# A change to a kernel

A Trainium2 kernel in raw Bass. Each change is traced through the code before it is run; then its result is given, and at the end why.

## The inputs

The reference program's inputs, by name, type and shape:

~~~text
L0_attn_x: float32 [16, 512, 128]
L0_attn_Wq: float32 [128, 128]
L0_attn_bq: float32 [128]
L0_attn_Wk: float32 [128, 128]
L0_attn_bk: float32 [128]
L0_attn_Wv: float32 [128, 128]
L0_attn_bv: float32 [128]
L0_attn_Wo: float32 [128, 128]
L0_attn_bo: float32 [128]
L0_ffn_shared_up: float32 [2, 64, 128]
L0_ffn_shared_down: float32 [2, 128, 64]
L0_ffn_routed_up: float32 [16, 64, 128]
L0_ffn_routed_down: float32 [16, 128, 64]
L0_ffn_router_w: float32 [16, 128]
L1_attn_qw: float16 [128, 128]
L1_attn_kw: float16 [128, 128]
L1_attn_vw: float16 [128, 128]
L1_attn_ow: float16 [128, 128]
L1_ffn_router_w: float32 [128, 8]
L1_ffn_router_b: float32 [8]
L1_ffn_w1: float32 [8, 128, 1024]
L1_ffn_w2: float32 [8, 512, 128]
~~~

## The kernel

This version passes the check below. Parts that the changes do not touch are left out, as marked.

~~~python
from contextlib import ExitStack
import numpy as np
import concourse.bass as bass
from concourse import mybir
ALU = mybir.AluOpType
ACT = mybir.ActivationFunctionType
F32 = mybir.dt.float32
F16 = mybir.dt.float16
BF16 = mybir.dt.bfloat16
I32 = mybir.dt.int32
U32 = mybir.dt.uint32
AX_X = mybir.AxisListType.X
P = 128
B, L, D = 16, 512, 128
NT = L // P
H, HD = 16, 8
G = H // 4
MROW = 4 * HD
NR0, TOPK, ED = 16, 4, 64
NC = 1 + NR0 * ED // P
KVW = 2 * D + 1 + NR0
E1, F1 = 8, 512
FC = F1 // P
CAP = B * L + P
NTILE = B * NT + E1
U = 4
LAG, AHEAD = 0, 0
NTAB = LAG + NTILE + AHEAD
EPS = 1e-5
EPS_Z = 1e-4
BIG = 256.0
NSENT = 4
K_ID, K_NEG, K_BD, K_TRI, K_ONE, K_SINB, K_COSB, K_RC, K_RS, K_W, K_SC, K_E, K_J = range(13)
WIDTHS = [P, P, P, P, P, L, L, L, L, 1, 2 * NT, 3 * E1 + 1, NTAB]
KO = np.concatenate([[0], np.cumsum(WIDTHS)]).astype(int)
# ... lines 36 to 38 left out
    def put(k, v):
        t[:, KO[k]:KO[k + 1]] = v
# ... lines 41 to 59 left out
class Flow:
    def __init__(self, nc, plan):
        self.nc, self.plan, self.seen = nc, plan, {}
        self.base, self.n, self.sems, self.events = {}, {}, {}, {}
        self.loop, self.turn, self.turns = None, None, 1
    def sem(self, name, handle, credit):
        self.sems[name], self.base[name], self.n[name] = handle, credit, 0
        if credit:
            self.nc.sync.nop().then_inc(handle, credit)
    def mark(self, ins, name, sem, by=1):
        ins.then_inc(self.sems[sem], by)
        self.n[sem] += by
        self.events[name] = (sem, self.loop, self.base[sem] + self.n[sem])
        if self.loop:
            self.seen[(self.loop, name)] = (sem, self.n[sem])
    def value(self, name):
        maybe, name = name.startswith("?"), name.lstrip("?")
        if self.loop:
            if name in self.events and self.events[name][1] == self.loop:
                return (*self.events[name][::2], True)
            if (self.loop, name) in self.plan:
                sem, k = self.plan[(self.loop, name)]
                return sem, self.base[sem] - self.plan[(self.loop, "total", sem)] + k, True
        if name not in self.events:
            assert not self.plan or maybe, name
            return None, 0, False
        return (*self.events[name][::2], False)
    def wait(self, eng, *names):
        most = {}
        for name in filter(None, names):
            sem, const, turns = self.value(name)
            if sem and (sem not in most or most[sem] < (turns, const)):
                most[sem] = turns, const
        for i, (sem, (turns, const)) in enumerate(most.items()):
            if i and eng is self.nc.sync:
                eng.sem_inc(self.junk, 1)
            step = self.plan.get((self.loop, "total", sem), 1)
            eng.wait_ge(self.sems[sem], self.turn * step + const if turns else const)
    def all(self, eng, *sems):
        for s in sems:
            eng.wait_ge(self.sems[s], self.base[s] + self.n[s])
    def enter(self, loop, turn, turns):
        for s in self.n:
            self.base[s] += self.n[s]
            self.n[s] = 0
        self.loop, self.turn, self.turns = loop, turn, turns
    def leave(self):
        for s in self.n:
            self.seen[(self.loop, "total", s)] = self.n[s]
            rest = (self.turns - 1) * self.n[s]
            self.events = {k: (es, None, v + rest) if es == s and lo == self.loop else (es, lo, v)
                           for k, (es, lo, v) in self.events.items()}
            self.base[s] += self.turns * self.n[s]
            self.n[s] = 0
        self.loop = None
def program(nc, io, plan):
# ... lines 116 to 118 left out
    with ctx:
        where = [ctx]
        def sb(name, shape, dt=F32):
            return where[-1].enter_context(nc.sbuf_tensor(name, shape, dt))
        def sem(name, credit=1024):
            fl.sem(name, ctx.enter_context(nc.semaphore("s_" + name)), credit)
        junk = ctx.enter_context(nc.semaphore("s_junk"))
# ... lines 126 to 131 left out
        for s in ("scatter", "gather0", "gather1"):
            sem(s, 0)
        def alone(eng):
            eng.sem_inc(junk, 1)
        M, W = fl.mark, fl.wait
        X = sb("X", [P, B * NT, D])
        kc = sb("kc", [P, int(KO[-1])])
        base = sb("base", [P, E1])
# ... lines 140 to 142 left out
        def k(i):
            return kc[:, int(KO[i]):int(KO[i + 1])]
# ... lines 145 to 163 left out
        identb = sb("identb", [P, P], BF16)
        identh = sb("identh", [P, P], F16)
        negb = sb("negb", [P, P], BF16)
# ... lines 167 to 169 left out
        st = sb("st", [P, NT, 6])
# ... lines 171 to 177 left out
        qs = share[:, NT * KVW + 2 * L:NT * KVW + 4 * L].rearrange("p (s l) -> p s l", s=2)
        gates = share[:, :].rearrange("p (c l) -> p c l", c=NC - 1)
        qT = sb("qT", [P, L])
        kvm = sb("kvm", [P, 2, D])
        dm = sb("dm", [P, 2, D])
        den = sb("den", [P, L])
        at0 = sb("at0", [P, L])
        sm = sb("sm", [P, 3, NT])
        e0 = sb("e0", [P, NT, NR0])
        px = sb("px", [P, NT, NR0 + NSENT])
        top = sb("top", [P, NT, 8])
        rest = sb("rest", [P, NT, NR0 + NSENT])
        gate = sb("gate", [P, NT, NR0])
        gT = sb("gT", [NR0, L])
        hid = sb("hid", [P, NC, L])
        yT = sb("yT", [P, L])
        xh = sb("xh", [P, L], F16)
        xl = sb("xl", [P, L], F16)
        ra = sb("ra", [P, L])
        rb = sb("rb", [P, L])
        rq = sb("rq", [P, L])
        qkh = sb("qkh", [P, 2, L], F16)
        qkl = sb("qkl", [P, 2, L], F16)
        lg1 = sb("lg1", [P, NT, E1])
        s1 = sb("s1", [P, 5, NT])
# ... lines 203 to 207 left out
        slotu = sb("slotu", [P, NT], U32)
        qp = [even[:, 0], sb("qp1", [P, H, L], F16)]
        kp = [even[:, 1], sb("kp1", [P, H, L], F16)]
        vp = [sb(f"vp{i}", [P, NT, H, HD + 1]) for i in range(2)]
        nm = sb("nm", [P, 2, NT, 4])
        mt = sb("mt", [P, 2, NT, 4, 2], F16)
        mrow = sb("mrow", [8, 2, L], F16)
        pt = sb("pt", [P, 4, L])
        rsum = sb("rsum", [P, NT, 4])
        merged = sb("merged", [P, NT, H, HD])
        mT = sb("mT", [P, L])
        PS = ctx.enter_context(nc.psum_tensor("PS", [P, 8, L], F32))
        S0, ST0, PV0, WK0 = 0, 2, 4, 6
        x_d = io["x"].rearrange("b (t p) d -> p b t d", p=P)
        out_d = io["out"].rearrange("b (t p) d -> p b t d", p=P)
        relay = {n: nc.dram_tensor("relay_" + n, [H, 4, HD, L], F16, kind="Internal").ap() for n in "qk"}
        gate_d = nc.dram_tensor("gate_rows", [NR0, L], F32, kind="Internal").ap()
        xs_d = nc.dram_tensor("xs", [(E1 + 1) * CAP, D], F32, kind="Internal").ap()
        ys_d = nc.dram_tensor("ys", [(LAG + NTILE) * P, D], F32, kind="Internal").ap()
# ... lines 227 to 233 left out
        for e in (pe, act, dve, pool):
            W(e, "weights", "x")
        M(sp.dma_start(X[:, NT:, :], x_d[:, 1:].rearrange("p b t d -> p (b t) d")), "all x", "rest in", 16)
        act.copy(identb[:, :], ident)
        act.copy(identh[:, :], ident)
        act.copy(negb[:, :], k(K_NEG))
        act.copy(trib[:, :], k(K_TRI))
        act.copy(oneb[:, :], k(K_ONE))
        M(act.copy(wo1[:, :], o16[:, :]), "casts", "act")
        pool.memset(neghalf[:, :], -0.5)
        pool.memset(zeros[:, :], 0.0)
        pool.memset(px[:, :, NR0:], -1.0)
        M(pool.memset(vp[0][:, :, :, HD:], 1.0), "fills", "pool")
        M(pool.memset(vp[1][:, :, :, HD:], 1.0), "fills", "pool")
        M(dve.tensor_copy(base[:, :], kc[:, int(KO[K_E]):int(KO[K_E]) + E1]), "base", "dve")
        for i in range(2):
            for n, tile in (("q", qp[i]), ("k", kp[i])):
                M(dve.memset(tile[:, :, :].rearrange("p h l -> p (h l)").bitcast(F32), 0.0), f"{n} zero {i}", "dve")
            W(act, f"k zero {i}")
            M(act.copy(kp[i][MROW:MROW + 2, :, :].rearrange("p h l -> p (h l)"),
                       kc[MROW:MROW + 2, int(KO[K_W]):int(KO[K_W]) + 1].to_broadcast([2, H * L])), "k ones", "act")
        for e in (pe, act, dve, pool, sp):
            W(e, "casts", "fills", "base", "k ones", "q zero 1")
        ring = [0, "?none", "?none", None]
        def bank(hold=False):
            i = 1 - ring[3] if ring[3] is not None else ring[0]
            ring[0] = 1 - i
            if hold:
                ring[3] = i
            return i, ring[1 + i], PS[:, WK0 + i, :]
        def norm(n, xt, *free):
            alone(dve)
            for t in range(NT):
                m = dve.bn_stats(st[:, t, :], xt[:, t, :])
            M(m, n + "stats", "dve")
            W(dve, n + "stats")
            alone(dve)
            for t in range(NT):
                m = dve.bn_aggr(mv[:, t, :], st[:, t, :])
            M(m, n + "mean", "dve")
            W(pool, n + "mean")
            alone(pool)
            M(pool.tensor_scalar(ve[:, :], mv[:, :, 1], EPS, None, ALU.add), n + "var", "pool")
            W(pool, n + "var")
            M(pool.tensor_tensor(rstd[:, :], ve[:, :], neghalf[:, :], ALU.pow), n + "rstd", "pool")
            yield
            W(dve, n + "rstd", *free)
            for t in range(NT):
                m = dve.tensor_scalar(xn[:, t, :], xt[:, t, :], mv[:, t, 0:1], rstd[:, t:t + 1],
                                      ALU.subtract, ALU.mult)
            M(m, n + "xn", "dve")
            yield
        def softmax(n, src, width, ex, out):
            M(dve.tensor_reduce(sm[:, 0, :], src, AX_X, ALU.max), n + "mx", "dve")
            W(dve, n + "mx")
            M(dve.tensor_tensor(ex, src, sm[:, 0, :].unsqueeze(2).to_broadcast([P, NT, width]), ALU.subtract),
              n + "sub", "dve")
            W(act, n + "sub")
            M(act.activation(ex, ex, ACT.Exp), n + "exp", "act")
            yield
            W(dve, n + "exp")
            M(dve.tensor_reduce(sm[:, 1, :], ex, AX_X, ALU.add), n + "sum", "dve")
            W(dve, n + "sum")
            M(dve.reciprocal(sm[:, 2, :], sm[:, 1, :]), n + "rs", "dve")
            W(dve, n + "rs")
            M(dve.tensor_tensor(out, ex, sm[:, 2, :].unsqueeze(2).to_broadcast([P, NT, width]), ALU.mult),
              n + "p", "dve")
            W(dve, n + "p")
        def turn(n, src, free):
            i, used, ps = bank()
            W(pe, free, used)
            for t in range(NT):
                m = pe.transpose(ps[:, t * P:(t + 1) * P], src(t), ident)
            M(m, n, "pe")
            return i, ps
        def first_part(b, par):
            xt = X[:, bass.ds(b * NT, NT), :]
            yield from norm("0 ", xt, "?0 xnT mm", "?1 xnT mm", "?sorted")
            i, ps = turn("0 xnT mm", lambda t: xn[:, t, :], "0 xn")
            W(act, "0 xnT mm", "?logits mm")
            M(act.copy(xnT[:, :], ps), "0 xnT", "act")
            ring[1 + i] = "0 xnT"
            yield
            for t in range(NT):
                i, used, ps = bank()
                W(pe, "0 xnT", used)
                M(pe.matmul(ps[:, 0:KVW], xnT[:, t * P:(t + 1) * P], wkv[:, :], start=True, stop=True),
                  f"kvr mm {t}", "pe")
                W(dve, f"kvr mm {t}", "?gated all")
# ... lines 323 to 342 left out
            for s in range(2):
                for t in range(NT):
                    m = pe.matmul(ps[:, s * 256:s * 256 + D + 1], ks[:, t, s, :], kvr[:, t, D:2 * D + 1],
                                  start=(t == 0), stop=(t == NT - 1))
            M(m, "kv mm", "pe")
            W(dve, "kv mm", "?attn mm")
            for s in range(2):
                dve.tensor_tensor(kvm[:, s, :], ps[:, s * 256:s * 256 + D], k(K_BD), ALU.mult)
                m = dve.tensor_scalar(dm[:, s, :], k(K_BD), ps[:, s * 256 + D:s * 256 + D + 1], None, ALU.mult)
            M(m, "kv", "dve")
            ring[1 + i] = "kv"
            yield
            yield from softmax("r0 ", kvr[:, :, 2 * D + 1:], NR0, e0[:, :, :], px[:, :, 0:NR0])
            i, used, ps = bank()
            j, used2, ps2 = bank()
            W(pe, "kv", "q sin cos", used, used2)
            for s in range(2):
                pe.matmul(ps, kvm[:, s, :], qs[:, s, :], start=(s == 0), stop=(s == 1))
            for s in range(2):
                m = pe.matmul(ps2, dm[:, s, :], qs[:, s, :], start=(s == 0), stop=(s == 1))
            M(m, "attn mm", "pe")
            alone(dve)
            for t in range(NT):
                m = dve.max(top[:, t, :], px[:, t, 0:NR0])
            M(m, "top", "dve")
            W(dve, "top")
            M(dve.memset(top[:, :, TOPK:], -1.0), "top four", "dve")
            W(dve, "top four")
            alone(dve)
            for t in range(NT):
                m = dve.match_replace(rest[:, t, :], top[:, t, :], px[:, t, :], 0.0)
            M(m, "rest", "dve")
            W(dve, "rest", "?gT mm")
            M(dve.tensor_tensor(gate[:, :, :], px[:, :, 0:NR0], rest[:, :, 0:NR0], ALU.subtract), "gate", "dve")
            yield
            W(dve, "attn mm")
            M(dve.tensor_scalar(den[:, :], ps2, EPS_Z, None, ALU.max), "den", "dve")
            W(dve, "den")
            M(dve.reciprocal(den[:, :], den[:, :]), "rden", "dve")
            W(dve, "rden", "?downs")
            M(dve.tensor_tensor(at0[:, :], ps, den[:, :], ALU.mult), "attn", "dve")
            ring[1 + i] = "attn"
            ring[1 + j] = "attn"
            yield
            i, used, ps = bank()
            W(pe, "gate", used)
            for t in range(NT):
                m = pe.transpose(ps[0:NR0, t * P:(t + 1) * P], gate[:, t, :], ident)
            M(m, "gT mm", "pe")
            W(act, "gT mm", "?gate out")
            M(act.copy(gT[:, :], ps[0:NR0, :]), "gT", "act")
            ring[1 + i] = "gT"
            W(sp, "gT", "?gates")
            M(sp.dma_start(gate_d, gT[:, :]), "gate out", "gate out", 16)
            W(sp, "gate out", "attn mm", "r0 p")
            for i in range(2):
                src = gate_d.rearrange("(c i) l -> i c l", i=2)[i].unsqueeze(0).to_broadcast([ED, NC - 1, L])
                M(sp.dma_start(gates[i * ED:(i + 1) * ED, :, :], src), "gates", "gate in", 16)
            yield
            for c in range(NC):
                i, used, ps = bank()
                W(pe, used)
                M(pe.matmul(ps, up[:, c * P:(c + 1) * P], xnT[:, :], start=True, stop=True), f"up mm {c}", "pe")
                W(act, f"up mm {c}", "?downs")
                M(act.copy(hid[:, c, :], ps), f"up {c}", "act")
                ring[1 + i] = f"up {c}"
                yield
            for c in range(0, NC, 3):
                W(act, f"up {c + 2}")
                M(act.activation(hid[:, c:c + 3, :], hid[:, c:c + 3, :], ACT.Gelu), f"gelu {c // 3}", "act")
            yield
            for c in range(NC):
                if c:
                    W(pool, f"gelu {c // 3}", "gates")
                    M(pool.tensor_tensor(hid[:, c, :], hid[:, c, :], gates[:, c - 1, :], ALU.mult),
                      f"gated {c}" if c < NC - 1 else "gated all", "pool")
            i, used, acc = bank(hold=True)
            for c in range(NC):
                if c % 2:
                    yield
                W(pe, "gelu 0" if not c else f"gated {c}" if c < NC - 1 else "gated all", not c and used)
                pe.matmul(acc, down[:, c, :], hid[:, c, :], start=(c == 0), stop=False)
            M(pe.matmul(acc, wo[:, :], at0[:, :], start=False, stop=True), "downs", "pe")
            W(act, "downs", "?y mm")
            M(act.activation(yT[:, :], acc, ACT.Identity, bias=cols[:, 1:2]), "yT", "act")
            ring[1 + i], ring[3] = "yT", None
            yield
            i, ps = turn("y mm", lambda t: yT[:, t * P:(t + 1) * P], "yT")
            W(dve, "y mm")
            M(dve.tensor_tensor(xt, xt, ps.rearrange("p (t d) -> p t d", t=NT), ALU.add), "x1", "dve")
            ring[1 + i] = "x1"
            W(dve, "x1")
            yield from norm("1 ", xt, "0 xnT mm")
            i, ps = turn("1 xnT mm", lambda t: xn[:, t, :], "1 xn")
            W(act, "1 xnT mm", f"up mm {NC - 1}", "?v mm")
# ... lines 438 to 451 left out
            ring[1 + i] = "logits"
            yield
            for n in range(2):
                got = []
                for s in range(2):
                    i, used, ps = bank()
                    w = qk16[:, (2 * n + s) * D:(2 * n + s + 1) * D]
                    W(pe, "xl", used)
                    pe.matmul(ps, w, xh[:, :], start=True, stop=False)
                    m = pe.matmul(ps, w, xl[:, :], start=False, stop=True)
                    M(m, f"qk mm {n}{s}", "pe")
                    got.append((i, ps))
                W(dve, f"qk mm {n}0", "?rotated")
                dve.tensor_tensor(ra[:, :], got[0][1], k(K_RC), ALU.mult)
                W(dve, f"qk mm {n}1")
                M(dve.tensor_tensor(rb[:, :], got[1][1], k(K_RS), ALU.mult), f"rope {n}", "dve")
                for i, _ in got:
                    ring[1 + i] = f"rope {n}"
                W(pool, f"rope {n}", "?low 1", "?low 0")
                M(pool.tensor_tensor(rq[:, :], ra[:, :], rb[:, :], ALU.add), "rotated", "pool")
                yield
                W(act, "rotated", "?relayed out")
                M(act.copy(qkh[:, n, :], rq[:, :]), f"high {n}", "act")
                W(dve, f"high {n}", "?relayed out")
                M(dve.tensor_tensor(qkl[:, n, :], rq[:, :], qkh[:, n, :], ALU.subtract), f"low {n}", "dve")
                yield
            W(sp, "low 1", "?relayed in")
            for n, (name, order) in enumerate((("q", "hlhl"), ("k", "hllh"))):
                for c, part in enumerate(order):
                    src = qkh if part == "h" else qkl
                    M(sp.dma_start(relay[name][:, c], src[:, n, :]), "relayed out", "relay out", 16)
            W(sp, "relayed out", f"?scores {par}")
            M(sp.dma_start(qp[par][MROW:MROW + 2, :, :], qp[par][2 * MROW:2 * MROW + 2, :, :]),
              "relayed in", "relay in", 16)
            for name, dst in (("q", qp[par]), ("k", kp[par])):
                M(sp.dma_start(dst[0:MROW, :, :], relay[name].rearrange("h c d l -> (c d) h l")),
                  "relayed in", "relay in", 16)
            i, used, ps = bank()
            W(pe, "xl", used)
            for t in range(NT):
                o = ps[:, t * P:(t + 1) * P]
                pe.matmul(o, xh[:, t * P:(t + 1) * P], v16[:, :], start=True, stop=False)
                m = pe.matmul(o, xl[:, t * P:(t + 1) * P], v16[:, :], start=False, stop=True)
            M(m, "v mm", "pe")
            W(act, "v mm", f"?pv {par}")
            M(act.copy(vp[par][:, :, :, 0:HD], ps.rearrange("p (t h d) -> p t h d", t=NT, h=H)), f"v {par}", "act")
            ring[1 + i] = f"v {par}"
            yield
            yield from softmax("r1 ", lg1[:, :, :], E1, e1[:, :, :], p1[:, :, :])
            pm = pmax[:, bass.ds(b * NT, NT)]
            dve.tensor_reduce(s1[:, 3, :], p1[:, :, :], AX_X, ALU.max)
            M(dve.tensor_reduce(pm, p1[:, :, :], AX_X, ALU.max), "p max", "dve")
            W(dve, "p max")
            desc = kc[:, int(KO[K_E]) + E1:int(KO[K_E]) + 2 * E1].unsqueeze(1).to_broadcast([P, NT, E1])
            M(dve.tensor_tensor(rk[:, :, :], p1[:, :, :], s1[:, 3, :].unsqueeze(2).to_broadcast([P, NT, E1]),
                                ALU.is_equal), "is max", "dve")
            W(dve, "is max")
            M(dve.tensor_tensor(rk[:, :, :], rk[:, :, :], desc, ALU.mult), "order", "dve")
            W(dve, "order")
            M(dve.tensor_reduce(s1[:, 4, :], rk[:, :, :], AX_X, ALU.max), "first", "dve")
# ... lines 512 to 529 left out
            M(dve.tensor_tensor(base[:, :], base[:, :], ps[:, NT * E1:(NT + 1) * E1], ALU.add), "base", "dve")
# ... lines 531 to 533 left out
            sl = slots[:, bass.ds(b * NT, NT)]
            M(dve.tensor_reduce(s1[:, 2, :], rk[:, :, :], AX_X, ALU.add), "slot", "dve")
            W(dve, "slot", "?sorted")
            dve.tensor_copy(sl, s1[:, 2, :])
            M(dve.tensor_copy(slotu[:, :], s1[:, 2, :]), "slots", "dve")
            W(pool, "slots")
            alone(pool)
            for t in range(NT):
                M(pool.indirect_dma_start(xs_d, bass.IndirectOffsetOnAxis(ap=slotu[:, t:t + 1], axis=0),
                                          xn[:, t, :], None), "sorted", "scatter", 16)
            yield
        S_UNITS = [((0, 1, 2, 3), 0), ((0, 1), 1), ((2, 3), 1)] + [((j,), t) for t in (2, 3) for j in range(4)]
        sring = [0]
        def max_unit(par, g, n):
            heads, qt = S_UNITS[n]
            N = (qt + 1) * P
            i = sring[0]
            sring[0] ^= 1
            ps = PS[:, S0 + i, :]
            W(pe, f"?max bank {i}", n == 0 and "relayed in")
            for m, j in enumerate(heads):
                pe.matmul(ps[:, m * N:(m + 1) * N], qp[par][:, 4 * g + j, qt * P:(qt + 1) * P],
                          kp[par][:, 4 * g + j, 0:N], start=(m == 0), stop=False, skip_group_check=True)
            nh = len(heads)
            sc = ps[:, 0:nh * N].rearrange("p (j c) -> p j c", j=nh)
            m = pe.matmul(sc[:, :, qt * P:], identb[:, :], negb[:, :].unsqueeze(1).to_broadcast([P, nh, P]),
                          start=False, stop=True, skip_group_check=True)
            M(m, f"max mm {n}", "pe")
            W(dve, f"max mm {n}")
            M(dve.tensor_reduce(nm[:, g % 2, qt, heads[0]:heads[0] + nh], sc, AX_X, ALU.max, negate=True),
              f"max bank {i}", "dve")
        def max_parts(g):
            W(dve, f"?m mm {g % 2}", "max bank 0", "max bank 1")
            M(dve.tensor_scalar(mt[:, g % 2, :, :, 0], nm[:, g % 2, :, :], 1.0 / BIG, None, ALU.mult), "m high", "dve")
            W(dve, "m high")
            M(dve.scalar_tensor_tensor(out=mt[:, g % 2, :, :, 1], in0=mt[:, g % 2, :, :, 0], scalar=-BIG,
                                       in1=nm[:, g % 2, :, :], op0=ALU.mult, op1=ALU.add), "m low", "dve")
        def max_rows(par, g):
            i, used, ps = bank()
            ps = ps.bitcast(F16)
            W(pe, "m low", used)
            alone(pe)
            for t in range(NT):
                m = pe.transpose(ps[0:8, t * P:(t + 1) * P], mt[:, g % 2, t, :, :].rearrange("p a b -> p (a b)"),
                                 identh[:, :])
            M(m, f"m mm {g % 2}", "pe")
            W(act, f"m mm {g % 2}", f"?m in {g % 2}")
            M(act.copy(mrow[:, g % 2, :], ps[0:8, 0:L]), "m row", "act")
            ring[1 + i] = "m row"
            W(sp, "m row")
            for j in range(4):
                M(sp.dma_start(qp[par][MROW:MROW + 2, 4 * g + j, :], mrow[2 * j:2 * j + 2, g % 2, :]),
                  f"m in {g % 2}", f"m{g % 2}", 16)
        PAIR = [[(0, 0, 0)], [(0, 1, 0), (0, 3, 384)], [(1, 0, 0)], [(1, 1, 0), (1, 3, 384)], [(0, 2, 0), (1, 2, 256)]]
        NS = 5 * H // 2
        def score_slot(par, u):
            g = u // 10
            i = u % 2
            ps = PS[:, ST0 + i, :]
            W(pe, f"?exp {(u - 2) % 4}", u % 10 == 0 and f"m in {g % 2}")
            for j, kt, o in PAIR[u % 5]:
                h = u // 5 * 2 + j
                m = pe.matmul(ps[:, o:o + L - kt * P], kp[par][:, h, kt * P:(kt + 1) * P], qp[par][:, h, kt * P:],
                              start=True, stop=True, skip_group_check=True)
            M(m, "st mm" if u < NS - 1 else f"scores {par}", "pe")
            W(act, "st mm" if u < NS - 1 else f"scores {par}", f"?pv slot {u % 4}")
            M(act.activation(pt[:, u % 4, :], ps, ACT.Exp, scale=1.0 / SCALE), f"exp {u % 4}", "act")
            W(pool, f"exp {u % 4}")
            alone(pool)
            step = PAIR[u % 5][-1][2]
            if step:
                d = pt[:, u % 4, :].rearrange("p (a c) -> p a c", c=P)[:, 0:step // P + 1:step // P, :]
                n = 2
            else:
                d, n = pt[:, u % 4, 0:P].unsqueeze(1), 1
            M(pool.affine_select(out=d, in_=d, compare_op=ALU.is_ge, fill=0.0, base=0,
                                 pattern=[[0, n], [1, P]], channel_multiplier=-1), f"causal {u % 4}", "pool")
        def value_slot(par, u):
            g = u // 10
            W(pe, f"causal {u % 4}", u == 0 and f"v {par}", u % 10 == 0 and f"?heads {g % 2}")
            for j, kt, o in PAIR[u % 5]:
                h = u // 5 * 2 + j
                for qt in range(kt, NT):
                    at = (qt * 4 + h % 4) * (HD + 1)
                    c = o + (qt - kt) * P
                    m = pe.matmul(PS[:, PV0 + g % 2, at:at + HD + 1], pt[:, u % 4, c:c + P], vp[par][:, kt, h, :],
                                  start=(u % 10 == 0 and qt == 0), stop=(kt == qt), skip_group_check=True)
            M(m, f"pv slot {u % 4}", "pe")
            if u == NS - 1:
                fl.events[f"pv {par}"] = fl.events[f"pv slot {u % 4}"]
                if fl.loop:
                    fl.seen[(fl.loop, f"pv {par}")] = fl.seen[(fl.loop, f"pv slot {u % 4}")]
        def heads_out(g):
            o = PS[:, PV0 + g % 2, 0:16 * (HD + 1)].rearrange("p (t j c) -> p t j c", t=NT, j=4)
            W(dve, f"pv slot {(10 * g + 9) % 4}", f"?heads {(g + 1) % 2}", g == 0 and "?mT mm")
            M(dve.reciprocal(rsum[:, :, :], o[:, :, :, HD]), "r sum", "dve")
            W(dve, "r sum")
            M(dve.tensor_tensor(merged[:, :, 4 * g:4 * g + 4, :], o[:, :, :, 0:HD],
                                rsum[:, :, :].unsqueeze(3).to_broadcast([P, NT, 4, HD]), ALU.mult),
              f"heads {g % 2}", "dve")
        def attention(b, par, following):
            xt = X[:, bass.ds(b * NT, NT), :]
            nxt = []
            for u in range(NS + 2):
                if u < NS:
                    if u % 10 == 0 and u < NS - 10:
                        nxt = [(par, u // 10 + 1, n) for n in range(len(S_UNITS))]
                    score_slot(par, u)
                if u == NS - 2 and following is not None:
                    nxt = [(following, 0, n) for n in range(len(S_UNITS))]
                if nxt:
                    max_unit(*nxt.pop(0))
                if u >= 2:
                    value_slot(par, u - 2)
                if nxt:
                    max_unit(*nxt.pop(0))
                if u < NS - 10 and u % 10 == 6:
                    max_parts(u // 10 + 1)
                if u < NS - 10 and u % 10 == 7:
                    max_rows(par, u // 10 + 1)
                if u % 10 == 1 and u > 1:
                    heads_out(u // 10 - 1)
                yield
            if nxt:
                for a in nxt[:4]:
                    max_unit(*a)
            yield
            i, ps = turn("mT mm", lambda t: merged[:, t, :, :].rearrange("p h d -> p (h d)"), f"heads {(G - 1) % 2}")
            W(act, "mT mm", "?out mm")
            M(act.copy(mT[:, :], ps), "mT", "act")
            ring[1 + i] = "mT"
            for a in nxt[4:]:
                max_unit(*a)
            if following is not None:
                max_parts(0)
            yield
            i, used, ps = bank()
            W(pe, "mT", used)
            for t in range(NT):
                m = pe.matmul(ps[:, t * P:(t + 1) * P], mT[:, t * P:(t + 1) * P], wo1[:, :], start=True, stop=True)
            M(m, "out mm", "pe")
            W(dve, "out mm")
            M(dve.tensor_tensor(xt, xt, ps.rearrange("p (t d) -> p t d", t=NT), ALU.add), "x2", "dve")
            ring[1 + i] = "x2"
            if following is not None:
                max_rows(following, 0)
            yield
        def together(main, side, by):
            at, done = 0, 0
            for _ in main:
                at += 1
                while side is not None and done * by < at * N_SIDE:
                    if next(side, "end") == "end":
                        side = None
                    done += 1
            for _ in side or ():
                pass
        N_SIDE, BY = 58, 36
        for _ in first_part(0, 0):
            pass
        for n in range(len(S_UNITS)):
            max_unit(0, 0, n)
        max_parts(0)
        max_rows(0, 0)
        engines = ("pe", "act", "dve", "pool")
        dmas = ("rest in", "gate out", "gate in", "relay out", "relay in", "m0", "m1", "scatter")
        for e in (pe, act, dve, pool, sp):
            fl.all(e, *engines, *dmas)
            alone(e)
        with nc.Fori(0, B // 2 - 1) as it:
            fl.enter("batches", it, B // 2 - 1)
            ring[:] = fl.plan.get("ring", ring)
            ring[0] = 0
            for par in range(2):
                together(attention(it * 2 + par, par, 1 - par), first_part(it * 2 + par + 1, 1 - par), BY)
            fl.seen["ring"] = list(ring)
            fl.leave()
        together(attention(B - 2, 0, 1), first_part(B - 1, 1), BY)
        W(sp, "scores 0")
        M(sp.dma_start(w1, io["w1"]), "w1", "w1", 16)
        W(sp, "gated all", "q sin cos", "attn", "attn mm", "gate")
        M(sp.dma_start(w2[:, :], io["w2"]), "w1", "w1", 16)
        for _ in attention(B - 1, 1, None):
            pass
        for e in (pe, act, dve, pool, sp):
            fl.all(e, *engines, *dmas)
            alone(e)
        where.pop().close()
        where.append(ctx.enter_context(ExitStack()))
# ... lines 723 to 736 left out
        E = kc[:, int(KO[K_E]):int(KO[K_E]) + E1]
        idx9 = kc[:, int(KO[K_E]) + 2 * E1:int(KO[K_E + 1])]
        step = [0]
        def D_(ins):
            step[0] += 1
            M(ins, f"chain {step[0]}", "dve")
            W(dve, f"chain {step[0]}")
# ... lines 744 to 755 left out
        def over_j(v):
            return v.unsqueeze(2).to_broadcast([P, E1 + 1, NTAB])
# ... lines 758 to 817 left out
            def turned(u):
                W(pe, f"glu {u}", u > 0 and f"aT {u - 1}")
                for c in range(FC):
                    m = pe.transpose(PS[:, 5, c * P:(c + 1) * P], act1[:, u % 2, c * P:(c + 1) * P], ident)
                M(m, f"aT mm {u}", "pe")
                W(dve, f"aT mm {u}", f"y mm {u - 2}" if u >= 2 else f"?y mm {u + 2}")
                M(dve.tensor_copy(aT[:, u % 2, :], PS[:, 5, :]), f"aT {u}", "dve")
            def outputs(u):
                W(pe, f"aT {u}", u >= 2 and f"y copy {u - 2}")
                w2off = offs[u] // 2
                for c in range(FC):
                    m = pe.matmul(PS[:, 6 + u % 2, 0:D], aT[:, u % 2, c * P:(c + 1) * P],
                                  w2[:, bass.ds(w2off + c * D, D)], start=(c == 0), stop=(c == FC - 1))
                M(m, f"y mm {u}", "pe")
                W(act, f"y mm {u}", u == 0 and "?ys out")
                M(act.copy(ysb[:, u, :], PS[:, 6 + u % 2, 0:D]), f"y copy {u}", "act")
                W(sp, f"y copy {u}")
                M(sp.dma_start(ys_d[bass.ds((it * U + u) * P, P), :], ysb[:, u, :]), "ys out", "ys", 16)
# ... lines 836 to 870 left out
SCALE = float(np.sqrt(np.float16(D)))
_INS = [("x", (B, L, D), "float32"), ("consts", (P, int(KO[-1])), "float32"), ("wkv", (P, KVW), "float32"),
# ... lines 873 to 877 left out
def build(nc, plan):
    io = {n: nc.dram_tensor("in_" + n, list(s), mybir.dt.from_np(np.dtype(d)), kind="ExternalInput").ap()
          for n, s, d in _INS}
    io["out"] = nc.dram_tensor("out_y", [B, L, D], F32, kind="ExternalOutput").ap()
    return program(nc, io, plan)
# ... lines 883 to 901 left out
def kernel(**inputs):
    import concourse.bacc as _bacc
    from concourse.bass_utils import run_bass_kernel_spmd as _run
    plan = build(_bacc.Bacc("TRN2", target_bir_lowering=False, num_devices=1), {})
    nc = _bacc.Bacc("TRN2", target_bir_lowering=False, num_devices=1)
    assert build(nc, plan) == plan
    arrays = {"in_" + n: np.ascontiguousarray(v) for n, v in layouts({n: np.asarray(v) for n, v in inputs.items()}).items()}
    r = _run(nc, [arrays], core_ids=[0])
    return r.results[0]["out_y"]
~~~

## The check

Each version is built for the chip and then run in the instruction-level simulator with its race detector on. The run must end, and the outputs must be finite and agree with the reference within bounds. A version can fail by a data race, a semaphore race, a deadlock, NaN or inf, wrong values, a read of memory that it has not written, or a refusal by the build. The simulator fills memory that was never written with NaN and refuses most reads of bytes that still belong to an earlier tile. The race detector takes semaphore waits and drains, with what follows from them, as order. Queue order serves between TensorE's matmuls and transposes, except in the row-tile case below; on another engine it does not order a compute instruction's write after an earlier compute instruction's read, whatever the distance. It also counts as data races, when nothing orders them, two engines on one PSUM bank and 32-partition quadrant, reads included; two matmuls from different row tiles of one tiling mode into one bank and quadrant; and two Pool instructions in which different Q7 cores both read or both write the same 16 partitions, the cores being counted from each operand's start partition. A wait on an engine's compute instruction covers its earlier compute instructions. Most reads of SBUF or PSUM bytes last written under another tensor's name are refused, padding included.

## Change 1, to the kernel above

~~~diff
--- before.py
+++ after.py
@@ -188,14 +188,13 @@
         top = sb("top", [P, NT, 8])
         rest = sb("rest", [P, NT, NR0 + NSENT])
         gate = sb("gate", [P, NT, NR0])
-        gT = sb("gT", [NR0, L])
         hid = sb("hid", [P, NC, L])
         yT = sb("yT", [P, L])
+        gT = yT[0:NR0, :]
         xh = sb("xh", [P, L], F16)
         xl = sb("xl", [P, L], F16)
         ra = sb("ra", [P, L])
         rb = sb("rb", [P, L])
-        rq = sb("rq", [P, L])
         qkh = sb("qkh", [P, 2, L], F16)
         qkl = sb("qkl", [P, 2, L], F16)
         lg1 = sb("lg1", [P, NT, E1])
@@ -208,12 +207,15 @@
         slotu = sb("slotu", [P, NT], U32)
         qp = [even[:, 0], sb("qp1", [P, H, L], F16)]
         kp = [even[:, 1], sb("kp1", [P, H, L], F16)]
-        vp = [sb(f"vp{i}", [P, NT, H, HD + 1]) for i in range(2)]
+        vp = [sb(f"vp{i}", [P, NT, H, 2 * HD + 1], F16) for i in range(2)]
         nm = sb("nm", [P, 2, NT, 4])
         mt = sb("mt", [P, 2, NT, 4, 2], F16)
         mrow = sb("mrow", [8, 2, L], F16)
-        pt = sb("pt", [P, 4, L])
+        pt = sb("pt", [P, 2, L])
+        ph = sb("ph", [P, 4, L], F16)
+        pl = sb("pl", [P, 4, L], F16)
         rsum = sb("rsum", [P, NT, 4])
+        mlow = sb("mlow", [P, NT, 4, HD])
         merged = sb("merged", [P, NT, H, HD])
         mT = sb("mT", [P, L])
         PS = ctx.enter_context(nc.psum_tensor("PS", [P, 8, L], F32))
@@ -243,8 +245,8 @@
         pool.memset(neghalf[:, :], -0.5)
         pool.memset(zeros[:, :], 0.0)
         pool.memset(px[:, :, NR0:], -1.0)
-        M(pool.memset(vp[0][:, :, :, HD:], 1.0), "fills", "pool")
-        M(pool.memset(vp[1][:, :, :, HD:], 1.0), "fills", "pool")
+        M(pool.memset(vp[0][:, :, :, HD:HD + 1], 1.0), "fills", "pool")
+        M(pool.memset(vp[1][:, :, :, HD:HD + 1], 1.0), "fills", "pool")
         M(dve.tensor_copy(base[:, :], kc[:, int(KO[K_E]):int(KO[K_E]) + E1]), "base", "dve")
         for i in range(2):
             for n, tile in (("q", qp[i]), ("k", kp[i])):
@@ -306,7 +308,7 @@
                 m = pe.transpose(ps[:, t * P:(t + 1) * P], src(t), ident)
             M(m, n, "pe")
             return i, ps
-        def first_part(b, par):
+        def first_part(b):
             xt = X[:, bass.ds(b * NT, NT), :]
             yield from norm("0 ", xt, "?0 xnT mm", "?1 xnT mm", "?sorted")
             i, ps = turn("0 xnT mm", lambda t: xn[:, t, :], "0 xn")
@@ -353,6 +355,20 @@
             ring[1 + i] = "kv"
             yield
             yield from softmax("r0 ", kvr[:, :, 2 * D + 1:], NR0, e0[:, :, :], px[:, :, 0:NR0])
+            alone(dve)
+            for t in range(NT):
+                m = dve.max(top[:, t, :], px[:, t, 0:NR0])
+            M(m, "top", "dve")
+            W(dve, "top")
+            M(dve.memset(top[:, :, TOPK:], -1.0), "top four", "dve")
+            W(dve, "top four")
+            alone(dve)
+            for t in range(NT):
+                m = dve.match_replace(rest[:, t, :], top[:, t, :], px[:, t, :], 0.0)
+            M(m, "rest", "dve")
+            W(dve, "rest", "?gT mm")
+            M(dve.tensor_tensor(gate[:, :, :], px[:, :, 0:NR0], rest[:, :, 0:NR0], ALU.subtract), "gate", "dve")
+            yield
             i, used, ps = bank()
             j, used2, ps2 = bank()
             W(pe, "kv", "q sin cos", used, used2)
@@ -361,20 +377,6 @@
             for s in range(2):
                 m = pe.matmul(ps2, dm[:, s, :], qs[:, s, :], start=(s == 0), stop=(s == 1))
             M(m, "attn mm", "pe")
-            alone(dve)
-            for t in range(NT):
-                m = dve.max(top[:, t, :], px[:, t, 0:NR0])
-            M(m, "top", "dve")
-            W(dve, "top")
-            M(dve.memset(top[:, :, TOPK:], -1.0), "top four", "dve")
-            W(dve, "top four")
-            alone(dve)
-            for t in range(NT):
-                m = dve.match_replace(rest[:, t, :], top[:, t, :], px[:, t, :], 0.0)
-            M(m, "rest", "dve")
-            W(dve, "rest", "?gT mm")
-            M(dve.tensor_tensor(gate[:, :, :], px[:, :, 0:NR0], rest[:, :, 0:NR0], ALU.subtract), "gate", "dve")
-            yield
             W(dve, "attn mm")
             M(dve.tensor_scalar(den[:, :], ps2, EPS_Z, None, ALU.max), "den", "dve")
             W(dve, "den")
@@ -384,12 +386,14 @@
             ring[1 + i] = "attn"
             ring[1 + j] = "attn"
             yield
+        def second_part(b, par):
+            xt = X[:, bass.ds(b * NT, NT), :]
             i, used, ps = bank()
             W(pe, "gate", used)
             for t in range(NT):
                 m = pe.transpose(ps[0:NR0, t * P:(t + 1) * P], gate[:, t, :], ident)
             M(m, "gT mm", "pe")
-            W(act, "gT mm", "?gate out")
+            W(act, "gT mm", "?gate out", "?y mm")
             M(act.copy(gT[:, :], ps[0:NR0, :]), "gT", "act")
             ring[1 + i] = "gT"
             W(sp, "gT", "?gates")
@@ -411,15 +415,14 @@
                 W(act, f"up {c + 2}")
                 M(act.activation(hid[:, c:c + 3, :], hid[:, c:c + 3, :], ACT.Gelu), f"gelu {c // 3}", "act")
             yield
+            i, used, acc = bank(hold=True)
             for c in range(NC):
                 if c:
-                    W(pool, f"gelu {c // 3}", "gates")
-                    M(pool.tensor_tensor(hid[:, c, :], hid[:, c, :], gates[:, c - 1, :], ALU.mult),
-                      f"gated {c}" if c < NC - 1 else "gated all", "pool")
-            i, used, acc = bank(hold=True)
-            for c in range(NC):
-                if c % 2:
                     yield
+                if c < NC - 1:
+                    W(pool, f"gelu {(c + 1) // 3}", "gates")
+                    M(pool.tensor_tensor(hid[:, c + 1, :], hid[:, c + 1, :], gates[:, c, :], ALU.mult),
+                      f"gated {c + 1}" if c < NC - 2 else "gated all", "pool")
                 W(pe, "gelu 0" if not c else f"gated {c}" if c < NC - 1 else "gated all", not c and used)
                 pe.matmul(acc, down[:, c, :], hid[:, c, :], start=(c == 0), stop=False)
             M(pe.matmul(acc, wo[:, :], at0[:, :], start=False, stop=True), "downs", "pe")
@@ -461,19 +464,19 @@
                     m = pe.matmul(ps, w, xl[:, :], start=False, stop=True)
                     M(m, f"qk mm {n}{s}", "pe")
                     got.append((i, ps))
-                W(dve, f"qk mm {n}0", "?rotated")
+                W(dve, f"qk mm {n}0", "?low 1", "?low 0")
                 dve.tensor_tensor(ra[:, :], got[0][1], k(K_RC), ALU.mult)
                 W(dve, f"qk mm {n}1")
                 M(dve.tensor_tensor(rb[:, :], got[1][1], k(K_RS), ALU.mult), f"rope {n}", "dve")
                 for i, _ in got:
                     ring[1 + i] = f"rope {n}"
-                W(pool, f"rope {n}", "?low 1", "?low 0")
-                M(pool.tensor_tensor(rq[:, :], ra[:, :], rb[:, :], ALU.add), "rotated", "pool")
+                W(pool, f"rope {n}", "?high 1", "?high 0")
+                M(pool.tensor_tensor(ra[:, :], ra[:, :], rb[:, :], ALU.add), "rotated", "pool")
                 yield
                 W(act, "rotated", "?relayed out")
-                M(act.copy(qkh[:, n, :], rq[:, :]), f"high {n}", "act")
+                M(act.copy(qkh[:, n, :], ra[:, :]), f"high {n}", "act")
                 W(dve, f"high {n}", "?relayed out")
-                M(dve.tensor_tensor(qkl[:, n, :], rq[:, :], qkh[:, n, :], ALU.subtract), f"low {n}", "dve")
+                M(dve.tensor_tensor(qkl[:, n, :], ra[:, :], qkh[:, n, :], ALU.subtract), f"low {n}", "dve")
                 yield
             W(sp, "low 1", "?relayed in")
             for n, (name, order) in enumerate((("q", "hlhl"), ("k", "hllh"))):
@@ -494,7 +497,10 @@
                 m = pe.matmul(o, xl[:, t * P:(t + 1) * P], v16[:, :], start=False, stop=True)
             M(m, "v mm", "pe")
             W(act, "v mm", f"?pv {par}")
-            M(act.copy(vp[par][:, :, :, 0:HD], ps.rearrange("p (t h d) -> p t h d", t=NT, h=H)), f"v {par}", "act")
+            v = ps.rearrange("p (t h d) -> p t h d", t=NT, h=H)
+            M(act.copy(vp[par][:, :, :, 0:HD], v), "v high", "act")
+            W(dve, "v high", f"?pv {par}")
+            M(dve.tensor_tensor(vp[par][:, :, :, HD + 1:], v, vp[par][:, :, :, 0:HD], ALU.subtract), f"v {par}", "dve")
             ring[1 + i] = f"v {par}"
             yield
             yield from softmax("r1 ", lg1[:, :, :], E1, e1[:, :, :], p1[:, :, :])
@@ -544,6 +550,8 @@
             yield
         S_UNITS = [((0, 1, 2, 3), 0), ((0, 1), 1), ((2, 3), 1)] + [((j,), t) for t in (2, 3) for j in range(4)]
         sring = [0]
+        VW = 2 * HD + 1
+        LOW_ON_POOL = (1, 3)
         def max_unit(par, g, n):
             heads, qt = S_UNITS[n]
             N = (qt + 1) * P
@@ -593,44 +601,49 @@
             W(pe, f"?exp {(u - 2) % 4}", u % 10 == 0 and f"m in {g % 2}")
             for j, kt, o in PAIR[u % 5]:
                 h = u // 5 * 2 + j
-                m = pe.matmul(ps[:, o:o + L - kt * P], kp[par][:, h, kt * P:(kt + 1) * P], qp[par][:, h, kt * P:],
-                              start=True, stop=True, skip_group_check=True)
+                pe.matmul(ps[:, o:o + L - kt * P], kp[par][:, h, kt * P:(kt + 1) * P], qp[par][:, h, kt * P:],
+                          start=(o == 0), stop=False, skip_group_check=True)
+            step = PAIR[u % 5][-1][2]
+            d = ps.rearrange("p (a c) -> p a c", c=P)
+            d = d[:, 0:step // P + 1:step // P, :] if step else d[:, 0:1, :]
+            n = 2 if step else 1
+            m = pe.matmul(d, negb[:, :], identb[:, :].unsqueeze(1).to_broadcast([P, n, P]),
+                          start=False, stop=True, skip_group_check=True)
             M(m, "st mm" if u < NS - 1 else f"scores {par}", "pe")
-            W(act, "st mm" if u < NS - 1 else f"scores {par}", f"?pv slot {u % 4}")
-            M(act.activation(pt[:, u % 4, :], ps, ACT.Exp, scale=1.0 / SCALE), f"exp {u % 4}", "act")
-            W(pool, f"exp {u % 4}")
-            alone(pool)
-            step = PAIR[u % 5][-1][2]
-            if step:
-                d = pt[:, u % 4, :].rearrange("p (a c) -> p a c", c=P)[:, 0:step // P + 1:step // P, :]
-                n = 2
-            else:
-                d, n = pt[:, u % 4, 0:P].unsqueeze(1), 1
-            M(pool.affine_select(out=d, in_=d, compare_op=ALU.is_ge, fill=0.0, base=0,
-                                 pattern=[[0, n], [1, P]], channel_multiplier=-1), f"causal {u % 4}", "pool")
+            W(act, "st mm" if u < NS - 1 else f"scores {par}", f"?p low {(u - 2) % 4}", f"?pv slot {u % 4}")
+            act.activation(pt[:, u % 2, :], ps, ACT.Exp, scale=1.0 / SCALE)
+            M(act.activation(ph[:, u % 4, :], ps, ACT.Exp, scale=1.0 / SCALE), f"exp {u % 4}", "act")
+            e, n = (pool, "pool") if u % 5 in LOW_ON_POOL else (dve, "dve")
+            W(e, f"exp {u % 4}", f"?pv slot {u % 4}")
+            M(e.tensor_tensor(pl[:, u % 4, :], pt[:, u % 2, :], ph[:, u % 4, :], ALU.subtract), f"p low {u % 4}", n)
         def value_slot(par, u):
             g = u // 10
-            W(pe, f"causal {u % 4}", u == 0 and f"v {par}", u % 10 == 0 and f"?heads {g % 2}")
+            W(pe, f"p low {u % 4}", u == 0 and f"v {par}", u % 10 == 0 and f"?heads {g % 2}")
             for j, kt, o in PAIR[u % 5]:
                 h = u // 5 * 2 + j
                 for qt in range(kt, NT):
-                    at = (qt * 4 + h % 4) * (HD + 1)
+                    at = (qt * 4 + h % 4) * VW
                     c = o + (qt - kt) * P
-                    m = pe.matmul(PS[:, PV0 + g % 2, at:at + HD + 1], pt[:, u % 4, c:c + P], vp[par][:, kt, h, :],
-                                  start=(u % 10 == 0 and qt == 0), stop=(kt == qt), skip_group_check=True)
+                    pe.matmul(PS[:, PV0 + g % 2, at:at + VW], ph[:, u % 4, c:c + P], vp[par][:, kt, h, :],
+                              start=(u % 10 == 0 and qt == 0), stop=False, skip_group_check=True)
+                    m = pe.matmul(PS[:, PV0 + g % 2, at:at + VW], pl[:, u % 4, c:c + P], vp[par][:, kt, h, :],
+                                  start=False, stop=(kt == qt), skip_group_check=True)
             M(m, f"pv slot {u % 4}", "pe")
             if u == NS - 1:
                 fl.events[f"pv {par}"] = fl.events[f"pv slot {u % 4}"]
                 if fl.loop:
                     fl.seen[(fl.loop, f"pv {par}")] = fl.seen[(fl.loop, f"pv slot {u % 4}")]
         def heads_out(g):
-            o = PS[:, PV0 + g % 2, 0:16 * (HD + 1)].rearrange("p (t j c) -> p t j c", t=NT, j=4)
+            o = PS[:, PV0 + g % 2, 0:16 * VW].rearrange("p (t j c) -> p t j c", t=NT, j=4)
             W(dve, f"pv slot {(10 * g + 9) % 4}", f"?heads {(g + 1) % 2}", g == 0 and "?mT mm")
             M(dve.reciprocal(rsum[:, :, :], o[:, :, :, HD]), "r sum", "dve")
             W(dve, "r sum")
-            M(dve.tensor_tensor(merged[:, :, 4 * g:4 * g + 4, :], o[:, :, :, 0:HD],
-                                rsum[:, :, :].unsqueeze(3).to_broadcast([P, NT, 4, HD]), ALU.mult),
-              f"heads {g % 2}", "dve")
+            r = rsum[:, :, :].unsqueeze(3).to_broadcast([P, NT, 4, HD])
+            m = merged[:, :, 4 * g:4 * g + 4, :]
+            dve.tensor_tensor(mlow[:, :, :, :], o[:, :, :, HD + 1:], r, ALU.mult)
+            M(dve.tensor_tensor(m, o[:, :, :, 0:HD], r, ALU.mult), "products", "dve")
+            W(dve, "products")
+            M(dve.tensor_tensor(m, m, mlow[:, :, :, :], ALU.add), f"heads {g % 2}", "dve")
         def attention(b, par, following):
             xt = X[:, bass.ds(b * NT, NT), :]
             nxt = []
@@ -639,7 +652,7 @@
                     if u % 10 == 0 and u < NS - 10:
                         nxt = [(par, u // 10 + 1, n) for n in range(len(S_UNITS))]
                     score_slot(par, u)
-                if u == NS - 2 and following is not None:
+                if u == NS - 10 and following is not None:
                     nxt = [(following, 0, n) for n in range(len(S_UNITS))]
                 if nxt:
                     max_unit(*nxt.pop(0))
@@ -651,21 +664,17 @@
                     max_parts(u // 10 + 1)
                 if u < NS - 10 and u % 10 == 7:
                     max_rows(par, u // 10 + 1)
+                if u == NS - 4 and following is not None:
+                    max_parts(0)
+                if u == NS - 3 and following is not None:
+                    max_rows(following, 0)
                 if u % 10 == 1 and u > 1:
                     heads_out(u // 10 - 1)
                 yield
-            if nxt:
-                for a in nxt[:4]:
-                    max_unit(*a)
-            yield
             i, ps = turn("mT mm", lambda t: merged[:, t, :, :].rearrange("p h d -> p (h d)"), f"heads {(G - 1) % 2}")
             W(act, "mT mm", "?out mm")
             M(act.copy(mT[:, :], ps), "mT", "act")
             ring[1 + i] = "mT"
-            for a in nxt[4:]:
-                max_unit(*a)
-            if following is not None:
-                max_parts(0)
             yield
             i, used, ps = bank()
             W(pe, "mT", used)
@@ -675,21 +684,33 @@
             W(dve, "out mm")
             M(dve.tensor_tensor(xt, xt, ps.rearrange("p (t d) -> p t d", t=NT), ALU.add), "x2", "dve")
             ring[1 + i] = "x2"
-            if following is not None:
-                max_rows(following, 0)
-            yield
-        def together(main, side, by):
-            at, done = 0, 0
+            yield
+        def together(main, *sides):
+            sides = [[gen, steps, lo, hi, 0] for gen, steps, lo, hi in sides if gen]
+            at = 0
             for _ in main:
                 at += 1
-                while side is not None and done * by < at * N_SIDE:
-                    if next(side, "end") == "end":
-                        side = None
-                    done += 1
-            for _ in side or ():
+                for s in sides:
+                    gen, steps, lo, hi, done = s
+                    while s[0] and s[4] * (hi - lo) < (at - lo) * steps:
+                        if next(gen, "end") == "end":
+                            s[0] = None
+                            break
+                        s[4] += 1
+            for s in sides:
+                for _ in s[0] or ():
+                    s[4] += 1
+                assert s[1] == s[4]
+        def attend(b, par, more=2):
+            together(attention(b, par, 1 - par if more else None),
+                     (second_part(b + 1, 1 - par) if more else None, STEPS2, 0, CUT),
+                     (first_part(b + 2) if more == 2 else None, STEPS1, CUT, NS + 4))
+        STEPS1, STEPS2, CUT = 12, 32, 29
+        for part in first_part(0), second_part(0, 0):
+            for _ in part:
                 pass
-        N_SIDE, BY = 58, 36
-        for _ in first_part(0, 0):
+        W(dve, "all x")
+        for _ in first_part(1):
             pass
         for n in range(len(S_UNITS)):
             max_unit(0, 0, n)
@@ -705,16 +726,15 @@
             ring[:] = fl.plan.get("ring", ring)
             ring[0] = 0
             for par in range(2):
-                together(attention(it * 2 + par, par, 1 - par), first_part(it * 2 + par + 1, 1 - par), BY)
+                attend(it * 2 + par, par)
             fl.seen["ring"] = list(ring)
             fl.leave()
-        together(attention(B - 2, 0, 1), first_part(B - 1, 1), BY)
+        attend(B - 2, 0, 1)
         W(sp, "scores 0")
         M(sp.dma_start(w1, io["w1"]), "w1", "w1", 16)
         W(sp, "gated all", "q sin cos", "attn", "attn mm", "gate")
         M(sp.dma_start(w2[:, :], io["w2"]), "w1", "w1", 16)
-        for _ in attention(B - 1, 1, None):
-            pass
+        attend(B - 1, 1, 0)
         for e in (pe, act, dve, pool, sp):
             fl.all(e, *engines, *dmas)
             alone(e)
~~~

### Trace

1. The hunks in order.
 - `gT` becomes `yT[0:NR0, :]`; `rq` goes.
 - `vp` becomes F16, 17 wide; `pt` has 2 slots; `ph`, `pl` (4 slots, F16) and `mlow` are new.
 - The fills cover one column, `HD:HD + 1`.
 - `first_part` splits into `first_part(b)` and `second_part(b, par)`. Top-k moves before "attn mm", and the gT copy also waits "?y mm".
 - The gating multiply moves into the down loop.
 - Rope works in place in `ra`.
 - v is split into high (ACT) and low (DVE).
 - `score_slot` masks by matmul, runs two exps and a subtraction on Pool or DVE.
 - `value_slot` and `heads_out` use `VW` = 17.
 - The following batch's max units move to u = 30, its parts to u = 36, its rows to u = 37.
 - `together` and `attend` interleave with step counts 12 and 32 and `CUT` = 29.

2. Space: vp 4608 to 4352, pt 8192 to 4096, ph and pl +8192, mlow +512, rq and gT -4096. The net is +256 bytes per partition. Some allocations are left out, so no total can be formed; the growth is small.

3. Can `gT` and `yT` collide? The gT write waits "gT mm", "?gate out" and "?y mm", so the last reader of yT is done. The yT write waits "downs"; PE waited "gated all", Pool waited "gates", and SP waited "gate out" before issuing that. The DMA read has therefore ended. Bytes and name are the same tensor's, so the alias is safe.

4. Top-k move. DVE now does max, memset, match_replace and gate right after "r0 p". Each waits its predecessor on the DVE semaphore, which also covers the previous batch's reads of `rest` and `top`. `gate` waits "?gT mm". `den` and `at0` follow "attn mm" as before, and at0 waits "?downs".

5. Down loop, NC = 9. At c = 0 Pool emits gated 1 after gelu 0; PE waits "gelu 0". At c = 1 Pool emits gated 2, PE waits gated 1. At c = 7 Pool emits hid[8] as "gated all" (7 < 7 is false) after gelu 2; at c = 8 PE waits it. Every event precedes its wait, and each gates index is c of 0..7.

6. Rope. DVE writes `ra` after "?low 1", "?low 0". For n = 1 the current low 0 has waited high 0, which waited "rotated", so both readers and the Pool write are over. rb's last reader is "rotated", covered by the same chain. Pool's in-place add follows rope n. Closed.

7. v split. ACT waits "v mm" and "?pv", DVE waits "v high" before reading the same PSUM bank, and the ring frees the bank on DVE's `v {par}`. No two engines share the bank unordered, and column 8 keeps the fill.

8. Mask matmul. PAIR[1]: the first matmul starts and covers 0..383, the second at 384 has start False on cleared bits and overwrites. Then d = blocks 0 and 3. PAIR[4]: lengths 256 and 256, d = blocks 0 and 2. PAIR[0]: block 0 only. The product is negb transposed, which suits rows of keys, while the max path uses negb itself. Both operands are bf16. The magnitude of K_NEG is in the constants left out; it already serves to keep masked keys out of the maximum.

9. Slots. At u = 6: ACT waits "st mm", "?p low 0" (mark of u = 4, the last reader of pt[0]) and "?pv slot 2" (u = 2, last reader of ph[2], pl[2]). p low 6 (6 % 5 = 1, Pool) waits exp 2. `value_slot(4)` waits "p low 0", which covers both exps. At u = 0 "p low 2" is the mark of u = 38, as 38 % 4 = 2; on the first turn the planned value is already met. At u = 39 the slot is 3, engine DVE. PE reuse of ST banks waits exp (u - 2), marked on the second activation. All closed.

10. Value bank: 16 * 17 = 272 fp32, within 512. Start only at u % 10 == 0, qt = 0, on the first ph matmul; pl then adds. Column 8 sums ph plus pl. `heads_out` writes mlow after "?heads" of the previous group and adds after "products". With one PSUM input each, the DVE operands are legal; the Trainium skill (PSUM) allows at most one.

11. Max units at u = 30. Is qp[following] filled? At `at` = 29, after u = 28, s[4] * 29 < 29 * 32 drives second_part through 32 steps, so "relayed in" has been emitted. Two units per u give 11 by u = 35; parts at 36 and rows at 37 follow. Does writing nm[:, 0] overtake max_parts(2) on DVE? PE waited "m low" in max_rows(2) at u = 17 and DVE waits the later max mm, which orders it. mrow[:, 0] waits "?m in 0".

12. Work banks. first_part takes two banks at once, which would return one bank twice under a hold. Under `together` it begins at `at` = 30, after second_part released the hold; no yield splits its two banks. attention yields 42 + 1 + 1 = 44 = NS + 4.

13. Assert on steps. second_part, printed yields: 1 + 9 + 1 + 8 + 1 + 2 + 1 + 4 + 1 + 1 + 1 = 30, so two must sit in left-out lines (438 to 451, 512 to 533). first_part prints 2 + 1 + 1 + 1 + 1 + 1 = 7, so five must sit in lines 323 to 342, which hold the rest of a four-trip loop. The deciding lines are left out; the numbers are plausible.

14. Batch order stays first, second, first, second. Loop turns 0..6 do attention 0..13, second 1..14, first 2..15; then attend(14) takes second 15, and attend(15) none. Names marked in first_part of the prior turn resolve through the plan; on turn 0 `fl.all` covers them. X of batch 1 before the loop is guarded by `W(dve, "all x")`. Units per body: 88, so sring parity holds. The w1 load waits scores 0, marked on the last mask matmul.

15. Weighing: no fault is met. The riskiest new access is the reuse of `pt[:, u % 2]`, closed by `?p low {(u - 2) % 4}`. Residual risk lies in unseen yields, the mask value and the total space. The forecast is a pass.

Verdict before the run: it passes the check (chance of passing: 83 in 100).

### Result

The version passed the check.

## Why change 1 passed

A near version failed with a data race:

~~~text
PsumBankConflict: PSUM bank conflict (core 0): DVE READ(PS) and the earlier PE WRITE(PS) both use PSUM bank 7, partitions 0-31, and nothing orders them: the earlier instruction is PE instruction #776 and engine DVE is only synchronized with PE instructions through #772.
Prior Instruction I-3538 :  PE Matmult out=[dt.float32@PS_set+3968:[[4096, 128], [1, 128]]] in=[dt.float32@kc_set:[[2794, 128], [1, 128]], dt.float32@merged_set+384:[[512, 128], [1, 128]]] start_tensor_calc=True stop_tensor_calc=True is_transpose=True tile_size=(128, 128) tile_position=(0, 0)  update:S[s_pe]++1
[cut]
~~~

From that version to this one:

~~~diff
--- before.py
+++ after.py
@@ -356,4 +356,18 @@
             yield
             yield from softmax("r0 ", kvr[:, :, 2 * D + 1:], NR0, e0[:, :, :], px[:, :, 0:NR0])
+            alone(dve)
+            for t in range(NT):
+                m = dve.max(top[:, t, :], px[:, t, 0:NR0])
+            M(m, "top", "dve")
+            W(dve, "top")
+            M(dve.memset(top[:, :, TOPK:], -1.0), "top four", "dve")
+            W(dve, "top four")
+            alone(dve)
+            for t in range(NT):
+                m = dve.match_replace(rest[:, t, :], top[:, t, :], px[:, t, :], 0.0)
+            M(m, "rest", "dve")
+            W(dve, "rest", "?gT mm")
+            M(dve.tensor_tensor(gate[:, :, :], px[:, :, 0:NR0], rest[:, :, 0:NR0], ALU.subtract), "gate", "dve")
+            yield
             i, used, ps = bank()
             j, used2, ps2 = bank()
@@ -364,18 +378,4 @@
                 m = pe.matmul(ps2, dm[:, s, :], qs[:, s, :], start=(s == 0), stop=(s == 1))
             M(m, "attn mm", "pe")
-            alone(dve)
-            for t in range(NT):
-                m = dve.max(top[:, t, :], px[:, t, 0:NR0])
-            M(m, "top", "dve")
-            W(dve, "top")
-            M(dve.memset(top[:, :, TOPK:], -1.0), "top four", "dve")
-            W(dve, "top four")
-            alone(dve)
-            for t in range(NT):
-                m = dve.match_replace(rest[:, t, :], top[:, t, :], px[:, t, :], 0.0)
-            M(m, "rest", "dve")
-            W(dve, "rest", "?gT mm")
-            M(dve.tensor_tensor(gate[:, :, :], px[:, :, 0:NR0], rest[:, :, 0:NR0], ALU.subtract), "gate", "dve")
-            yield
             W(dve, "attn mm")
             M(dve.tensor_scalar(den[:, :], ps2, EPS_Z, None, ALU.max), "den", "dve")
~~~

`first_part` takes both work banks for "attn mm" and gives them back only at `ring[1 + i] = "attn"` and `ring[1 + j] = "attn"`. No `yield` may let `attention` call `bank()` in between, because the ring entries there still name the earlier users. In this version the top-k block and its `yield` stand before the two `bank()` calls, so nothing splits the window.

In the near version that `yield` sat between "attn mm" and `W(dve, "attn mm")`. With 12 steps over 29 to 44, `first_part` stops at its eleventh yield when `at` = 42, since 10 * 15 < 156 but 11 * 15 is not. The 43rd step of `attention` is "mT mm". After two `bank()` calls the ring is back at the first bank.

The message fits: offset 3968 is 7 * 512 + 384, the fourth transpose of `merged`, PE #776. DVE had reached #772, likely the last "attn mm" matmul. The reader is likely the `at0` product.

The kernel before the change had the same `yield`. Its pace of 58 over 36 stopped at 10, then at 12, never at 11.

The rule comes from the code (`ring`) and the message; the Trainium skill (PSUM) also forbids two engines on one bank and quadrant at once.

On a chip. No chip run of this version is shown, and a pass in the simulator leaves that open.

The trace in hindsight. The forecast was right. Step 12 decided it: "no yield splits its two banks". It did not work out where `first_part` pauses, at 11 yields just before "mT mm", which shows how close the danger was; step 4 passed the moved block without noting that its `yield` left the bank window. Step 15 named the reuse of `pt` as the riskiest access, while the near version's run shows a failure at the work banks. Step 13 rested on left-out lines for five and two yields, step 8 on the left-out mask value, and step 2 could form no total. The pass settles all three doubts for the check: the assert on steps held, the mask worked and the memory fitted.

To carry over. When generators that share a ring of PSUM banks are paced anew, find every `yield` between a `bank()` call and the line that updates `ring`, and work out by the step counts whether the other generator calls `bank()` there.
